# Rewriting of the gate-selection step generator on the Vector engine (`choose_steps`)

A Trainium2 kernel in raw Bass, reviewed for correctness before it was run.

## The reference

~~~python
import numpy as np
import jax
import jax.numpy as jnp
def _softmax(x, axis=-1):
    return jax.nn.softmax(x, axis=axis)
def _gelu(x):
    return jax.nn.gelu(x, approximate=True)
def _silu(x):
    return jax.nn.silu(x)
def _sigmoid(x):
    return jax.nn.sigmoid(x)
def _layernorm(x, axis=-1, eps=1e-05):
    m = jnp.mean(x, axis=axis, keepdims=True)
    v = jnp.var(x, axis=axis, keepdims=True)
    return (x - m) / jnp.sqrt(v + eps)
def _scatter_add(tgt, idx, src, axis=0):
    return tgt.at[idx].add(src)
def _segment_sum(src, seg, n):
    return jax.ops.segment_sum(src, seg, n)
kernel_name = 'mk_audio_tower_d1_tok_audfeat768_r4_790319'
def setup_inputs(seed: int=0):
    np.random.seed(seed)
    _w = jnp.asarray
    def _rec_inputs():
        import jax
        import jax.numpy as jnp
        _rk = jax.random.key(seed)
        x = -4.65018e-05 + 0.999886 * jax.random.normal(jax.random.fold_in(_rk, 1), (64, 125, 192), jnp.float32)
        return x
    x = _rec_inputs()
    def _L0_tok_setup():
        import jax, jax.numpy as jnp
        import numpy as np
        key = jax.random.key(seed)
        ks = jax.random.split(key, 8)
        B, S, TD, DM = (16, 1024, 192, 192)
        s = 0.02
        return {'text_embeddings': jax.random.normal(ks[0], (B, S, TD), jnp.float32), 'W_w': jax.random.normal(ks[1], (DM, TD), jnp.float32) * s, 'W_b': jax.random.normal(ks[2], (DM,), jnp.float32) * s, 'b': jnp.zeros((DM,), jnp.float32), 'V_w': jax.random.normal(ks[3], (1, DM), jnp.float32) * s, 'V_b': jax.random.normal(ks[4], (1,), jnp.float32) * s, 'P_w': jax.random.normal(ks[5], (DM, TD), jnp.float32) * s, 'P_b': jax.random.normal(ks[6], (DM,), jnp.float32) * s, 'patch_len': 4, 'stride': 2}
    _L0_tok_all = _L0_tok_setup()
    _L0_tok_in = {k: v for k, v in _L0_tok_all.items() if k in ('W_w', 'W_b', 'b', 'V_w', 'V_b', 'P_w', 'P_b')}
    del _L0_tok_all
    def _L0_attn_setup():
        import jax, jax.numpy as jnp
        import numpy as np
        MAX_DIST = 100
        def _pos_bias(rel_emb, length):
            emb_sum = rel_emb[..., 0].sum(axis=-1)
            pos = jnp.arange(length)
            rel = pos[None, :] - pos[:, None]
            idx = jnp.clip(rel, -(MAX_DIST - 1), MAX_DIST - 1) + MAX_DIST - 1
            return emb_sum[:, idx]
        key = jax.random.key(seed)
        ks = jax.random.split(key, 6)
        b, s, e, h, d = (4, 512, 192, 8, 96)
        return {'x': jax.random.normal(ks[0], (b, s, e), dtype=jnp.float32), 'w_q': jax.random.normal(ks[1], (h, e, d), dtype=jnp.float32) * 0.02, 'w_k': jax.random.normal(ks[2], (h, e, d), dtype=jnp.float32) * 0.02, 'w_v': jax.random.normal(ks[3], (h, e, d), dtype=jnp.float32) * 0.02, 'w_o': jax.random.normal(ks[4], (h, d, e), dtype=jnp.float32) * 0.02, 'rel_emb': jax.random.normal(ks[5], (h, 2 * MAX_DIST - 1, d, 1), dtype=jnp.float32) * 0.02}
    _L0_attn_all = _L0_attn_setup()
    _L0_attn_in = {k: v for k, v in _L0_attn_all.items() if k in ('w_q', 'w_k', 'w_v', 'w_o', 'rel_emb')}
    del _L0_attn_all
    def _L0_ffn_setup():
        import jax, jax.numpy as jnp
        import numpy as np
        from jax import lax
        DIM = 192
        INTER = 128
        E = 8
        G = 4
        TOPK_G = 2
        TOPK = 2
        ROUTE_SCALE = 1.0
        def _gate(x2, gate_weight, gate_bias):
            T = x2.shape[0]
            scores = jax.nn.sigmoid(x2 @ gate_weight.T)
            s = scores + gate_bias
            sv = s.reshape(T, G, E // G)
            top2, _ = lax.top_k(sv, 2)
            group_scores = top2.sum(-1)
            _, gidx = lax.top_k(group_scores, TOPK_G)
            gmask = jnp.zeros((T, G), bool).at[jnp.arange(T)[:, None], gidx].set(True)
            masked = jnp.where(gmask[:, :, None], sv, -jnp.inf).reshape(T, E)
            _, idx = lax.top_k(masked, TOPK)
            w = jnp.take_along_axis(scores, idx, axis=1)
            w = w / (w.sum(-1, keepdims=True) + 1e-06) * ROUTE_SCALE
            return (w, idx)
        key = jax.random.key(seed)
        ks = jax.random.split(key, 9)
        s = 1.0 / np.sqrt(DIM)
        si = 1.0 / np.sqrt(INTER)
        return {'x': jax.random.normal(ks[0], (4, 1024, DIM), jnp.float32), 'gate_weight': jax.random.uniform(ks[1], (E, DIM), jnp.float32, -s, s), 'gate_bias': jnp.zeros((E,), jnp.float32), 'w1': jax.random.uniform(ks[2], (E, INTER, DIM), jnp.float32, -s, s), 'w2': jax.random.uniform(ks[3], (E, DIM, INTER), jnp.float32, -si, si), 'w3': jax.random.uniform(ks[4], (E, INTER, DIM), jnp.float32, -s, s), 'sw1': jax.random.uniform(ks[5], (INTER, DIM), jnp.float32, -s, s), 'sw2': jax.random.uniform(ks[6], (DIM, INTER), jnp.float32, -si, si), 'sw3': jax.random.uniform(ks[7], (INTER, DIM), jnp.float32, -s, s)}
    _L0_ffn_all = _L0_ffn_setup()
    _L0_ffn_in = {k: v for k, v in _L0_ffn_all.items() if k in ('gate_weight', 'gate_bias', 'w1', 'w2', 'w3', 'sw1', 'sw2', 'sw3')}
    del _L0_ffn_all
    return {'x': x, 'L0_tok_W_w': _L0_tok_in['W_w'], 'L0_tok_W_b': _L0_tok_in['W_b'], 'L0_tok_b': _L0_tok_in['b'], 'L0_tok_V_w': _L0_tok_in['V_w'], 'L0_tok_V_b': _L0_tok_in['V_b'], 'L0_tok_P_w': _L0_tok_in['P_w'], 'L0_tok_P_b': _L0_tok_in['P_b'], 'L0_attn_w_q': _L0_attn_in['w_q'], 'L0_attn_w_k': _L0_attn_in['w_k'], 'L0_attn_w_v': _L0_attn_in['w_v'], 'L0_attn_w_o': _L0_attn_in['w_o'], 'L0_attn_rel_emb': _L0_attn_in['rel_emb'], 'L0_ffn_gate_weight': _L0_ffn_in['gate_weight'], 'L0_ffn_gate_bias': _L0_ffn_in['gate_bias'], 'L0_ffn_w1': _L0_ffn_in['w1'], 'L0_ffn_w2': _L0_ffn_in['w2'], 'L0_ffn_w3': _L0_ffn_in['w3'], 'L0_ffn_sw1': _L0_ffn_in['sw1'], 'L0_ffn_sw2': _L0_ffn_in['sw2'], 'L0_ffn_sw3': _L0_ffn_in['sw3']}
def reference(x, L0_tok_W_w, L0_tok_W_b, L0_tok_b, L0_tok_V_w, L0_tok_V_b, L0_tok_P_w, L0_tok_P_b, L0_attn_w_q, L0_attn_w_k, L0_attn_w_v, L0_attn_w_o, L0_attn_rel_emb, L0_ffn_gate_weight, L0_ffn_gate_bias, L0_ffn_w1, L0_ffn_w2, L0_ffn_w3, L0_ffn_sw1, L0_ffn_sw2, L0_ffn_sw3):
    import jax
    import jax.numpy as jnp
    def _L0_tok_ref(text_embeddings, W_w, W_b, b, V_w, V_b, P_w, P_b, patch_len, stride):
        import jax, jax.numpy as jnp
        import numpy as np
        B, S, TD = text_embeddings.shape
        A = jnp.tanh(jnp.einsum('bst,dt->bsd', text_embeddings, W_w) + W_b + b)
        scores = jnp.einsum('bsd,od->bso', A, V_w)[..., 0] + V_b[0]
        starts = jnp.arange(0, S - patch_len + 1, stride)
        idx = starts[:, None] + jnp.arange(patch_len)
        sw = scores[:, idx]
        w = jax.nn.softmax(sw, axis=-1)
        xw = text_embeddings[:, idx]
        attended = jnp.einsum('bpl,bplt->bpt', w, xw)
        return jnp.einsum('bpt,dt->bpd', attended, P_w) + P_b
    def _L0_attn_ref(x, w_q, w_k, w_v, w_o, rel_emb):
        import jax, jax.numpy as jnp
        import numpy as np
        MAX_DIST = 100
        def _pos_bias(rel_emb, length):
            emb_sum = rel_emb[..., 0].sum(axis=-1)
            pos = jnp.arange(length)
            rel = pos[None, :] - pos[:, None]
            idx = jnp.clip(rel, -(MAX_DIST - 1), MAX_DIST - 1) + MAX_DIST - 1
            return emb_sum[:, idx]
        b, s, e = x.shape
        d = w_q.shape[-1]
        q = jnp.einsum('bse,hed->bhsd', x, w_q)
        k = jnp.einsum('bse,hed->bhsd', x, w_k)
        v = jnp.einsum('bse,hed->bhsd', x, w_v)
        scale = d ** (-0.5)
        logits = jnp.einsum('bhqd,bhkd->bhqk', q, k) * scale
        logits = logits + _pos_bias(rel_emb, s)[None]
        attn = jax.nn.softmax(logits, axis=-1)
        ctx = jnp.einsum('bhqk,bhkd->bhqd', attn, v)
        return jnp.einsum('bhsd,hde->bse', ctx, w_o)
    def _L0_ffn_ref(x, gate_weight, gate_bias, w1, w2, w3, sw1, sw2, sw3):
        import jax, jax.numpy as jnp
        import numpy as np
        from jax import lax
        DIM = 192
        INTER = 128
        E = 8
        G = 4
        TOPK_G = 2
        TOPK = 2
        ROUTE_SCALE = 1.0
        def _gate(x2, gate_weight, gate_bias):
            T = x2.shape[0]
            scores = jax.nn.sigmoid(x2 @ gate_weight.T)
            s = scores + gate_bias
            sv = s.reshape(T, G, E // G)
            top2, _ = lax.top_k(sv, 2)
            group_scores = top2.sum(-1)
            _, gidx = lax.top_k(group_scores, TOPK_G)
            gmask = jnp.zeros((T, G), bool).at[jnp.arange(T)[:, None], gidx].set(True)
            masked = jnp.where(gmask[:, :, None], sv, -jnp.inf).reshape(T, E)
            _, idx = lax.top_k(masked, TOPK)
            w = jnp.take_along_axis(scores, idx, axis=1)
            w = w / (w.sum(-1, keepdims=True) + 1e-06) * ROUTE_SCALE
            return (w, idx)
        B, S, D = x.shape
        x2 = x.reshape(-1, D)
        T = x2.shape[0]
        weights, indices = _gate(x2, gate_weight, gate_bias)
        cw = jnp.zeros((T, E), x.dtype).at[jnp.arange(T)[:, None], indices].add(weights)
        h1 = jnp.einsum('td,eid->tei', x2, w1)
        h3 = jnp.einsum('td,eid->tei', x2, w3)
        h = jax.nn.silu(h1) * h3
        y = jnp.einsum('tei,edi,te->td', h, w2, cw)
        z = jax.nn.silu(x2 @ sw1.T) * (x2 @ sw3.T) @ sw2.T
        return (y + z).reshape(B, S, D)
    h = _L0_tok_ref(x, L0_tok_W_w, L0_tok_W_b, L0_tok_b, L0_tok_V_w, L0_tok_V_b, L0_tok_P_w, L0_tok_P_b, 4, 2)
    h = h + _L0_attn_ref(_layernorm(h, axis=-1), L0_attn_w_q, L0_attn_w_k, L0_attn_w_v, L0_attn_w_o, L0_attn_rel_emb)
    h = h + _L0_ffn_ref(_layernorm(h, axis=-1), L0_ffn_gate_weight, L0_ffn_gate_bias, L0_ffn_w1, L0_ffn_w2, L0_ffn_w3, L0_ffn_sw1, L0_ffn_sw2, L0_ffn_sw3)
    return h
_drawn_inputs = setup_inputs
def setup_inputs(seed=0):
    import zlib
    import numpy as np
    out = dict(_drawn_inputs(seed))
    spreads = {'L0_tok_b': (0.0, 0.494), 'L0_ffn_gate_bias': (0.0, 0.1)}
    factors = {'L0_tok_W_b': 6.144}
    for name, (base, spread) in spreads.items():
        noise = np.random.default_rng([zlib.crc32(name.encode()), seed]).standard_normal(out[name].shape)
        drawn = base * np.exp(spread * noise) if base else spread * noise
        out[name] = jnp.asarray(drawn.astype(out[name].dtype))
    for name, factor in factors.items():
        out[name] = (out[name] * factor).astype(out[name].dtype)
    return out
~~~

## The kernel before

This version passed the check below.

Parts that the change does not touch are left out, as marked.

~~~python
import concourse.bass as bass
from concourse import mybir
from contextlib import ExitStack
FP32 = mybir.dt.float32
F32R = mybir.dt.float32r
ALU = mybir.AluOpType
ACT = mybir.ActivationFunctionType
AX = mybir.AxisListType.X
B, S, D = 64, 125, 192
NP = (S - 4) // 2 + 1
H, DH = 8, 96
E, INTER = 8, 128
GB = 4
NG = B // GB
PAIRS = GB // 2
TT = 2 * NP
GT = GB * NP
DA, DB = 128, D - 128
LO = 64
KS = LO + NP
HP = H // 2
LN_EPS = 1e-5
BIG = 1.5e38
# ... lines 24 to 34 left out
def audio_tower_kernel(nc, x, xT, tok_wT, tok_bias, tok_v, tok_vb, tok_pT, tok_pb, wqT, wkT, wvT, wo, rel, gate_w,
                       gate_b, w1T, w3T, w2T, sw1T, sw3T, sw2T, c_ident, c_band, c_diag, c_flip, c_pick, c_lt4,
                       c_lt8, out):
    scratch = nc.dram_tensor("bias_sums", [H, 2 * NP], FP32, kind="Internal")
    ctx = ExitStack()
    with ctx:
        def sb(name, shape, dt=FP32, where=ctx):
            return where.enter_context(nc.sbuf_tensor(name, shape, dt))
        def sem(name):
            return ctx.enter_context(nc.semaphore(name))
# ... lines 45 to 59 left out
        v_row, vb_col = sb("v_row", [S, D]), sb("vb_col", [S, 1])
        pb_row, gb_row = sb("pb_row", [TT, D]), sb("gb_row", [TT, E])
        ident = sb("ident", [128, 128])
        ident_r = sb("ident_r", [S, S], F32R)
# ... lines 64 to 66 left out
        pick_raw, pick = sb("pick_raw", [40, E, 128]), sb("pick", [40, E, 128], F32R)
        lt4, lt8 = sb("lt4", [TT, 16]), sb("lt8", [TT, 64])
        ones = sb("ones", [128, 128])
        minus_half = sb("minus_half", [TT, PAIRS])
# ... lines 71 to 96 left out
        x2_b2, x2_blo = sb("x2_b2", [2 * DB, GT], F32R), sb("x2_blo", [DB, GT], F32R)
        g_tanh, g_sig, g_sb = (sb("g_tanh", [TT, PAIRS * E]), sb("g_sig", [TT, PAIRS, E]), sb("g_sb", [TT, PAIRS, E]))
        g_grp, g_rank4, g_sel4 = (sb("g_grp", [TT, PAIRS, 4]), sb("g_rank4", [TT, PAIRS, 4]), sb("g_sel4", [TT, PAIRS, 4]))
        g_cmp4, g_eq4 = sb("g_cmp4", [TT, PAIRS, 16]), sb("g_eq4", [TT, PAIRS, 16])
        g_msk = sb("g_msk", [TT, PAIRS, E])
        g_cmp8, g_eq8 = sb("g_cmp8", [TT, PAIRS, 64]), sb("g_eq8", [TT, PAIRS, 64])
        g_rank8, g_w = sb("g_rank8", [TT, PAIRS, E]), sb("g_w", [TT, PAIRS, E])
        g_sum, g_rec = sb("g_sum", [TT, PAIRS]), sb("g_rec", [TT, PAIRS])
        g_cw = sb("g_cw", [TT, PAIRS, E])
        cwT = sb("cwT", [40, GT], F32R)
        act = [sb(f"act{n}", [INTER, 2, GT]) for n in range(2)]
# ... lines 108 to 122 left out
        bank = {n: ctx.enter_context(nc.psum_tensor(f"bank_{n}", [128, 512], FP32))
# ... lines 124 to 148 left out
        x2_mm, x2_hi, x2_lo = signal("x2_mm", 1), signal("x2_hi", 3), signal("x2_lo", 2)
        g_mm, g_th = signal("g_mm", 1), signal("g_th", 1)
        GATE_STEPS = 21
        g_step = signal("g_step", GATE_STEPS)
        cwt_mm, cwt_hi, cwt_lo = signal("cwt_mm", 1), signal("cwt_hi", 1), signal("cwt_lo", 1)
        cw_mm, w_ok = signal("cw_mm", HP), signal("w_ok", HP)
        up_mm, tanh_ok, u_ok, v_ok, hid_hi, hid_lo = (
# ... lines 156 to 158 left out
        def unit(u):
            return (1, slice(E, E + 1)) if u == 0 else (2, slice(2 * u - 2, 2 * u))
        class Section:
            def __init__(self, i, key):
# ... lines 163 to 169 left out
        LOOP = 3
# ... lines 171 to 177 left out
        Z_TILES = [(0, 0), (0, 1), (0, 2), (1, 2), (1, 0), (1, 1)]
        NORM_ON_VECTOR = (0, 1)
        UNITS = HP + 1
        USES = {}
# ... lines 182 to 189 left out
        for u in range(1, UNITS):
            USES["up", u] = ("logit" if u == 3 else "up", "f", u_ok, u + 1)
            USES["gate_up", u] = ("gate_up", "f", v_ok, u + 1)
        USES["o", 1] = ("probT", "a", h2_ok, 2)
        for n, (b, k) in enumerate([("logit", 1), ("ca", 2), ("probT", 4), ("cb", 6), ("gate_up", 7), ("up", 8)]):
            USES["z", n] = (b, "t", z_lo, k)
        for name, b, stage, sig, k in [
                (("score", 0), "s0", "t", a_tanh, 1), (("x2", 0), "s1", "f", x2_lo, 2),
                (("score", 1), "s1", "t", a_tanh, 2), (("y", 0), "s0", "y", out_ok, 1), (("gate", 0), "s1", "f", g_th, 1),
                (("scT", 0), "s0", "t", nm, 1), (("y", 1), "s1", "y", out_ok, 2), (("band", 0), "s0", "t", band_in, 1),
                (("mix", 0), "s1", "t", rden, 1), (("cwT", 0), "s0", "f", cwt_lo, 1), (("cw", 0), "s0", "f", w_ok, 1),
# ... lines 201 to 203 left out
        def free(pe, sec, name):
            order = [u for u in USES if USES[u][0] == USES[name][0]]
            here = [(sec, u) for u in order[:order.index(name)]]
            before = [(Section(sec.i - 1, sec.key - 1), u) for u in order] if sec.key >= 0 else []
            for where, u in reversed(before + here):
                _, stage, sig, k = USES[u]
# ... lines 210 to 214 left out
        UP_CHUNKS = 3
        SMALL_LOADS, LATE_LOADS = 5, 7
        PRODUCTS = [(k, hp, c0, cn) for k in range(2) for hp in range(HP) for c0, cn in ((0, DA), (DA, DB))]
        PREP_BANKS = ["logit", "probT", "ca", "cb", "up", "gate_up"]
        block = ctx.enter_context(nc.Block())
        @block.sync
        def _(sp):
# ... lines 222 to 246 left out
            def body(s):
                if s.y:
                    sp.wait_ge(*out_ok.at(s.yg, 2))
                    dst = out[bass.ds(s.yg * GB, GB), :, :].rearrange("(t b) p d -> (b p) t d", b=2)
                    sp.dma_start(dst, out_sb[:, :, :]).then_inc(out_sent.sem, 16)
                if s.t and s.key < NG - 2:
                    sp.wait_ge(*mix_mm.at(s.tg, 1))
                    load_x(s.tg + 1)
                if s.t:
                    sp.wait_ge(*xn_hi_ok.at(s.tg, 1))
                    sp.wait_ge(*xn_lo_ok.at(s.tg, 1))
                    if s.a:
                        sp.wait_ge(*cb_mm.at(s.ag, GB))
                    else:
                        sp.wait_ge(p_fill, 6)
                    for par in range(2):
# ... lines 263 to 269 left out
        def _(pe):
# ... lines 271 to 367 left out
            def experts(s, u, kind):
                if u == 0:
# ... lines 370 to 372 left out
                    last = hidden(E, 1, kind, at(("up", 0))[:, kind * GT:(kind + 1) * GT])
                else:
                    name = (("up", u), ("gate_up", u))[kind]
                    free(pe, s, name)
# ... lines 377 to 387 left out
            def down_proj(s, t):
# ... lines 389 to 393 left out
                order = [E, *range(E)]
                for n, e in enumerate(order):
                    if t == 0 and n == E - 1:
                        pe.wait_ge(*hid_lo.at(s.yg, UNITS))
                    if n:
# ... lines 399 to 414 left out
            def z_tiles(s, n):
# ... lines 416 to 422 left out
                for e in range(2):
                    hp, tile = (2 * half + kind, e) if kind < 2 else (2 * half + e, 2)
                    w = [q[:, hp, tile, :] for q in (qk_a[0], qk_a[1], qk_b)]
                    o = dst[:, e * GT:(e + 1) * GT]
# ... lines 427 to 432 left out
            def weights_transpose(s):
                free(pe, s, ("cwT", 0))
                pe.wait_ge(*g_step.at(s.fg, GATE_STEPS))
                for t in range(PAIRS):
                    last = nc.tensor.transpose(at(("cwT", 0))[0:E, t * TT:(t + 1) * TT], g_cw[:, t, :], ident[0:TT, 0:TT])
                last.then_inc(cwt_mm.sem, 1)
            def score_transpose(s):
                free(pe, s, ("scT", 0))
# ... lines 441 to 571 left out
        def _(ac):
# ... lines 573 to 586 left out
            def product_highs(first, end):
                for n in range(first, end):
# ... lines 589 to 592 left out
                    if k == 0:
                        dst = (qk_a[0][:, hp] if c0 == 0 else qk_b[0:DB, hp])
                        copy(dst[:, 0:2, :], src[:, :, 0:DA], DH ** -0.5)
                        copy(dst[:, 2, :].rearrange("p (h e) -> p h e", h=2), src[:, :, DA:D], DH ** -0.5)\
                            .then_inc(p_hi, 1)
                    elif c0 == 0:
                        copy(vo_a[0][:, hs, :], src).then_inc(p_hi, 1)
                    else:
                        copy(vo_b[0][0:DB, hp, :], src[:, 0, :])
                        copy(vo_b[0][DB:2 * DB, hp, :], src[:, 1, :]).then_inc(p_hi, 1)
# ... lines 603 to 619 left out
            def prob_hi(s, j):
# ... lines 621 to 623 left out
                elif s.key > 0:
                    ac.wait_ge(*cb_mm.at(s.ag - 1, GB))
                else:
                    ac.wait_ge(p_fill, 6)
                copy(probT[0:NP, :], bank["probT"][0:NP, 0:H * NP]).then_inc(pt_hi.sem, 1)
            def context_hi(s, j):
                pb = j % 2
                if s.key == 0 and j == 0:
                    ac.wait_ge(p_lo, 23)
                if pb == 0:
# ... lines 634 to 644 left out
            def hidden_hi(s, j):
                if j:
                    ac.wait_ge(*w_ok.at(s.fg, j))
                else:
                    ac.wait_ge(*v_ok.at(s.fg, 1))
                n, es = unit(j)
                if s.key == 1 and j == 0:
                    ac.wait_ge(p_lo, 27)
                copy(hid[0][:, es, :], act[j % 2][:, 0:n, :]).then_inc(hid_hi.sem, 1)
# ... lines 654 to 677 left out
            def z_high(s, n):
# ... lines 679 to 681 left out
                if kind < 2:
                    h0 = 4 * half + 2 * kind
                    copy(z_a[0][:, :, h0:h0 + 2, :].rearrange("p b h k -> p h b k"),
                         src[:, 0:2 * GT].rearrange("p (h b k) -> p h b k", h=2, b=GB)).then_inc(z_hi.sem, 1)
                else:
                    for par in range(2):
                        copy(z_b[0:DB, :, 4 * half + par:4 * half + 4:2, :].rearrange("p b h k -> p h b k"),
# ... lines 689 to 698 left out
            def body(s):
# ... lines 700 to 718 left out
                if s.f:
                    ac.wait_ge(*g_mm.at(s.fg, 1))
                    if s.key > 1:
                        ac.wait_ge(*g_step.at(s.fg - 1, 1))
                    nc.scalar.activation(g_tanh[:, :], at(("gate", 0))[0:TT, 0:PAIRS * E], ACT.Tanh, scale=0.5)\
                        .then_inc(g_th.sem, 1)
                    gate_tanh(s, 0)
                if s.a:
# ... lines 727 to 732 left out
                if s.f:
# ... lines 734 to 736 left out
                    if s.y:
                        ac.wait_ge(*out_ok.at(s.yg, 2))
                    else:
                        ac.wait_ge(*h2_ok.at(s.fg, 2))
                    copy(h2_res[:, :, :], h2[:, :, :]).then_inc(h2_kept.sem, 1)
# ... lines 742 to 766 left out
                if s.f:
                    ac.wait_ge(*cwt_mm.at(s.fg, 1))
                    if s.key > 1:
                        ac.wait_ge(*cw_mm.at(s.fg - 1, HP))
                    else:
                        ac.wait_ge(p_fill, 6)
                    copy(cwT[0:E, :], at(("cwT", 0))[0:E, 0:GT]).then_inc(cwt_hi.sem, 1)
# ... lines 774 to 801 left out
        def _(ve):
            v = nc.vector
            def low(out_, src, hi):
                return v.tensor_tensor(out_, src, hi.bitcast(FP32), ALU.subtract)
            v.memset(ones[:, :], 1.0).then_inc(p_fill, 1)
            v.memset(minus_half[:, :], -0.5).then_inc(p_fill, 1)
# ... lines 808 to 812 left out
            ve.wait_ge(d_rel, 16)
            v.tensor_reduce(rel_sum[:, :], rel_raw, axis=AX, op=ALU.add).then_inc(p_rel, 1)
            ve.wait_ge(d_ident, 16)
            v.tensor_copy(ident_r[:, :], ident[0:S, 0:S])
            ve.wait_ge(d_small, 16 * SMALL_LOADS)
            v.tensor_copy(band_mask[:, :], band_raw[:, :]).then_inc(p_const, 1)
            def product_lows(first, end):
                for n in range(first, end):
                    k, hp, c0, cn = PRODUCTS[n]
                    src = bank[PREP_BANKS[n % 6]][0:cn, 0:2 * D].rearrange("p (h e) -> p h e", h=2)
                    ve.wait_ge(p_hi, n + 1)
                    hs = slice(2 * hp, 2 * hp + 2)
                    if k == 0:
                        hi, lo = ((qk_a[0][:, hp], qk_a[1][:, hp]) if c0 == 0 else
                                  (qk_b[0:DB, hp], qk_b[DB:2 * DB, hp]))
                        for o_, i_, h_ in ((lo[:, 0:2, :], src[:, :, 0:DA], hi[:, 0:2, :]),
                                           (lo[:, 2, :].rearrange("p (h e) -> p h e", h=2), src[:, :, DA:D],
                                            hi[:, 2, :].rearrange("p (h e) -> p h e", h=2))):
                            last = v.scalar_tensor_tensor(out=o_, in0=i_, scalar=DH ** -0.5, in1=h_.bitcast(FP32),
                                                          op0=ALU.mult, op1=ALU.subtract)
                        last.then_inc(p_lo, 1)
                    elif c0 == 0:
                        low(vo_a[1][:, hs, :], src, vo_a[0][:, hs, :]).then_inc(p_lo, 1)
                    else:
                        low(vo_b[1][0:DB, hp, :], src[:, 0, :], vo_b[0][0:DB, hp, :])
                        low(vo_b[1][DB:2 * DB, hp, :], src[:, 1, :], vo_b[0][DB:2 * DB, hp, :]).then_inc(p_lo, 1)
            def bias_low():
                ve.wait_ge(p_hi, 17)
                low(bias[LO:KS, :, :], bias_raw[:, :, :], bias[0:NP, :, :]).then_inc(p_lo, 1)
                ve.wait_ge(d_late, 16 * LATE_LOADS)
                v.tensor_copy(flip[:, :], flip_raw[:, :])
                v.tensor_copy(pick[:, :, :], pick_raw[:, :, :]).then_inc(p_const, 1)
            def up_lows(first, end):
                for c in range(first, end):
                    es = slice(3 * c, 3 * c + 3)
                    ve.wait_ge(p_hi, 18 + 2 * c)
                    low(up_a[1][:, es], r_up_a[:, es], up_a[0][:, es]).then_inc(p_lo, 1)
                    ve.wait_ge(p_hi, 19 + 2 * c)
                    low(up_b[DB:2 * DB, es], r_up_b[:, es], up_b[0:DB, es]).then_inc(p_lo, 1)
            def other_lows():
                for c in range(UP_CHUNKS):
                    es = slice(3 * c, 3 * c + 3)
                    ve.wait_ge(p_hi, 24 + c)
                    low(down[1][:, es], r_down[:, es], down[0][:, es]).then_inc(p_lo, 1)
                ve.wait_ge(p_hi, 27)
                low(gw_a[1][:, :], gw_raw_a[:, :], gw_a[0][:, :])
                low(gw_b[DB:2 * DB, :], gw_raw_b[:, :], gw_b[0:DB, :]).then_inc(p_lo, 1)
            def norm_stats(s, g, t, src, st, mv, src_ok, st_ok, mv_ok):
                ve.wait_ge(*src_ok.at(g, t + 1))
                v.bn_stats(st[:, t, :], src[:, t, :]).then_inc(st_ok.sem, 1)
                ve.wait_ge(*st_ok.at(g, t + 1))
                v.memset(wait_cell[:, :], 0.0)
                v.bn_aggr(mv[:, t, :], st[:, t, :]).then_inc(mv_ok.sem, 1)
            def norm_eps(s, g, mv, veps, mv_ok, ve_ok):
                ve.wait_ge(*mv_ok.at(g, 2))
                v.tensor_scalar(veps[:, :], mv[:, :, 1], LN_EPS, None, ALU.add).then_inc(ve_ok.sem, 1)
            def norm_apply(s, g, src, mv, rs, dst, rs_ok, ok):
                ve.wait_ge(*rs_ok.at(g, 1))
                for t in range(PAIRS):
                    v.tensor_scalar(dst[:, t, :], src[:, t, :], mv[:, t, 0:1], rs[:, t:t + 1], ALU.subtract, ALU.mult)\
                        .then_inc(ok.sem, 1)
            def prob_lo(s, j):
                ve.wait_ge(*pt_hi.at(s.ag, j + 1))
                low(probT[LO:KS, :], bank["probT"][0:NP, 0:H * NP], probT[0:NP, :]).then_inc(pt_lo.sem, 1)
            def context_lo(s, j):
                pb = j % 2
                ve.wait_ge(*ca_hi.at(s.ag, j + 1))
                low(c_a[1][:, :, pb, :], bank["ca"][:, 0:H * NP].rearrange("p (h q) -> p h q", h=H),
                    c_a[0][:, :, pb, :]).then_inc(ca_lo.sem, 1)
                ve.wait_ge(*cb_hi.at(s.ag, 2 * j + 2))
                src = bank["cb"][0:DB, 0:H * NP].rearrange("p (h two q) -> p h two q", h=HP, two=2)
                for par in range(2):
                    p = slice(par * DB, (par + 1) * DB)
                    low(c_b[1][p, :, pb, :], src[:, :, par, :], c_b[0][p, :, pb, :]).then_inc(cb_lo.sem, 1)
            def gate_product(s, j):
                n = unit(j)[0]
                a = act[j % 2][:, 0:n, :].rearrange("p e t -> p (e t)")
                ve.wait_ge(*tanh_ok.at(s.fg, j + 1))
                v.scalar_tensor_tensor(out=a, in0=a, scalar=1.0, in1=at(("up", j))[:, 0:n * GT], op0=ALU.add,
                                       op1=ALU.mult).then_inc(u_ok.sem, 1)
                ve.wait_ge(*u_ok.at(s.fg, j + 1))
                other = bank["gate_up"][:, 0:n * GT] if n == 2 else bank["gate_up"][:, GT:2 * GT]
                v.scalar_tensor_tensor(out=a, in0=a, scalar=0.5, in1=other, op0=ALU.mult, op1=ALU.mult)\
                    .then_inc(v_ok.sem, 1)
            def weigh(s, u):
                a = act[u % 2][:, :, :].rearrange("p e t -> p (e t)")
                ve.wait_ge(*v_ok.at(s.fg, u + 1))
                ve.wait_ge(*cw_mm.at(s.fg, u))
                v.tensor_tensor(a, a, at(("cw", u - 1))[:, 0:2 * GT], ALU.mult).then_inc(w_ok.sem, 1)
            def residual(s, t):
                g = s.ag
                ve.wait_ge(*o_mm.at(g, t + 1))
                if t == 0:
                    ve.wait_ge(*h1_kept.at(g, 1))
                    if s.key > 0:
                        ve.wait_ge(*h2_kept.at(g - 1, 1))
                v.tensor_tensor(h2[:, t, :], at(("o", t))[0:TT, 0:D], h1_res[:, t, :], ALU.add).then_inc(h2_part.sem, 1)
                ve.wait_ge(*h2_part.at(g, t + 1))
                v.tensor_tensor(h2[:, t, :], at(("o", t))[0:TT, D:2 * D], h2[:, t, :], ALU.add).then_inc(h2_ok.sem, 1)
                norm_stats(s, g, t, h2, st2, mv2, h2_ok, st2_ok, mv2_ok)
            def emit(s, t):
                ve.wait_ge(*y_mm.at(s.yg, t + 1))
                if t == 0:
                    ve.wait_ge(*h2_kept.at(s.yg, 1))
                    if s.key > 2:
                        ve.wait_ge(*out_sent.at(s.yg - 1, 16))
                v.tensor_tensor(out_sb[:, t, :], at(("y", t))[0:TT, 0:D], h2_res[:, t, :], ALU.add)\
                    .then_inc(out_part.sem, 1)
                ve.wait_ge(*out_part.at(s.yg, t + 1))
                v.tensor_tensor(out_sb[:, t, :], at(("y", t))[0:TT, D:2 * D], out_sb[:, t, :], ALU.add)\
                    .then_inc(out_ok.sem, 1)
            def x_low(b, sig_hi, sig, g, xa, xb2, xblo):
                ve.wait_ge(*sig_hi.at(g, 3))
                low(xa[1][:, :], b[:, 0:GT], xa[0][:, :]).then_inc(sig.sem, 1)
                low(xblo[:, :], b[0:DB, GT:2 * GT], xb2[0:DB, :]).then_inc(sig.sem, 1)
            def z_low(s, n):
                half, kind = Z_TILES[n]
                src = at(("z", n))
                ve.wait_ge(*z_hi.at(s.tg, USES["z", n][3]))
                if kind < 2:
                    h0 = 4 * half + 2 * kind
                    low(z_a[1][:, :, h0:h0 + 2, :].rearrange("p b h k -> p h b k"),
                        src[:, 0:2 * GT].rearrange("p (h b k) -> p h b k", h=2, b=GB),
                        z_a[0][:, :, h0:h0 + 2, :].rearrange("p b h k -> p h b k")).then_inc(z_lo.sem, 1)
                else:
                    for par in range(2):
                        hs = slice(4 * half + par, 4 * half + 4, 2)
                        low(z_b[DB:2 * DB, :, hs, :].rearrange("p b h k -> p h b k"),
                            src[par * DB:(par + 1) * DB, 0:2 * GT].rearrange("p (h b k) -> p h b k", h=2, b=GB),
                            z_b[0:DB, :, hs, :].rearrange("p b h k -> p h b k")).then_inc(z_lo.sem, 1)
            def choose_steps(s):
                g = s.fg
                pairs = g_sb[:, :, :].rearrange("p t (g two) -> p t g two", two=2)
                masked = g_msk[:, :, :].rearrange("p t (g two) -> p t g two", two=2)
                def rank(val, cmp, eq, below, res, m):
                    vj = val[:, :, :].unsqueeze(2).to_broadcast([TT, PAIRS, m, m])
                    vi = val[:, :, :].unsqueeze(3).to_broadcast([TT, PAIRS, m, m])
                    c4, e4 = (q[:, :, :].rearrange("p t (i j) -> p t i j", i=m) for q in (cmp, eq))
                    lo = below[:, :].unsqueeze(1).to_broadcast([TT, PAIRS, m * m])
                    yield lambda: v.tensor_tensor(c4, vj, vi, ALU.is_gt)
                    yield lambda: v.tensor_tensor(e4, vj, vi, ALU.is_equal)
                    yield lambda: v.tensor_tensor(eq[:, :, :], eq[:, :, :], lo, ALU.mult)
                    yield lambda: v.tensor_tensor(cmp[:, :, :], cmp[:, :, :], eq[:, :, :], ALU.add)
                    yield lambda: v.tensor_reduce(res[:, :, :], c4, axis=AX, op=ALU.add)
                def all_steps():
                    yield lambda: v.tensor_scalar(g_sig[:, :, :].rearrange("p t e -> p (t e)"), g_tanh[:, :], 0.5, 0.5,
                                                  ALU.mult, ALU.add)
                    yield lambda: v.tensor_tensor(g_sb[:, :, :], g_sig[:, :, :],
                                                  gb_row[:, :].unsqueeze(1).to_broadcast([TT, PAIRS, E]), ALU.add)
                    yield lambda: v.tensor_tensor(g_grp[:, :, :], pairs[:, :, :, 0], pairs[:, :, :, 1], ALU.add)
                    yield from rank(g_grp, g_cmp4, g_eq4, lt4, g_rank4, 4)
                    yield lambda: v.tensor_scalar(g_sel4[:, :, :], g_rank4[:, :, :], 2.0, 2 * BIG, ALU.is_lt, ALU.mult)
                    yield lambda: v.tensor_scalar(g_sel4[:, :, :], g_sel4[:, :, :], BIG, None, ALU.subtract)
                    yield lambda: v.tensor_tensor(masked, pairs,
                                                  g_sel4[:, :, :].unsqueeze(3).to_broadcast([TT, PAIRS, 4, 2]), ALU.min)
                    yield from rank(g_msk, g_cmp8, g_eq8, lt8, g_rank8, 8)
                    yield lambda: v.scalar_tensor_tensor(out=g_w[:, :, :], in0=g_rank8[:, :, :], scalar=2.0,
                                                         in1=g_sig[:, :, :], op0=ALU.is_lt, op1=ALU.mult)
                    yield lambda: v.tensor_reduce(g_sum[:, :], g_w[:, :, :], axis=AX, op=ALU.add)
                    yield lambda: v.tensor_scalar(g_sum[:, :], g_sum[:, :], 1e-6, None, ALU.add)
                    yield lambda: v.reciprocal(g_rec[:, :], g_sum[:, :])
                    yield lambda: v.tensor_tensor(g_cw[:, :, :], g_w[:, :, :],
                                                  g_rec[:, :].unsqueeze(2).to_broadcast([TT, PAIRS, E]), ALU.mult)
                for n, step in enumerate(all_steps()):
                    if n == 0:
                        ve.wait_ge(*g_th.at(g, 1))
                    else:
                        ve.wait_ge(*g_step.at(g, n))
                    if n == GATE_STEPS - 1 and s.key > 1:
                        ve.wait_ge(*cwt_mm.at(g - 1, 1))
                    step().then_inc(g_step.sem, 1)
                    yield
            def logit_max(s, j):
                lg = bank["logit"][0:NP, 0:H * NP].rearrange("p (h k) -> p h k", h=H)
                ve.wait_ge(*l_mm.at(s.ag, j + 1))
                v.tensor_reduce(row_max[:, :], lg, axis=AX, op=ALU.max).then_inc(mx_ok.sem, 1)
                ve.wait_ge(*mx_ok.at(s.ag, j + 1))
                if j >= 2:
                    ve.wait_ge(*pt_mm.at(s.ag, j - 1))
                elif s.key > 0:
                    ve.wait_ge(*pt_mm.at(s.ag - 1, j + 3))
                v.tensor_tensor(prob[j % 2][:, :, :], lg, row_max[:, :].unsqueeze(2).to_broadcast([NP, H, NP]),
                                ALU.subtract).then_inc(sub_ok.sem, 1)
            def prob_sum(s, j):
                ve.wait_ge(*exp_ok.at(s.ag, j + 1))
                v.tensor_reduce(row_sum[:, :], prob[j % 2][:, :, :], axis=AX, op=ALU.add).then_inc(sum_ok.sem, 1)
                ve.wait_ge(*sum_ok.at(s.ag, j + 1))
                if j:
                    ve.wait_ge(*pn_ok.at(s.ag, j))
                elif s.key > 0:
                    ve.wait_ge(*pn_ok.at(s.ag - 1, GB))
                v.reciprocal(row_rec[:, :], row_sum[:, :]).then_inc(rec_ok.sem, 1)
                if j in NORM_ON_VECTOR:
                    ve.wait_ge(*rec_ok.at(s.ag, j + 1))
                    q = prob[j % 2][:, :, :]
                    v.tensor_tensor(q, q, row_rec[:, :].unsqueeze(2).to_broadcast([NP, H, NP]), ALU.mult)\
                        .then_inc(pn_ok.sem, 1)
            def score_sum(s):
                ve.wait_ge(*av.at(s.tg, 1))
                v.tensor_reduce(score_raw[:, :], tanh_sb[:, :, :], axis=AX, op=ALU.add).then_inc(sc_raw.sem, 1)
                ve.wait_ge(*sc_raw.at(s.tg, 1))
                v.tensor_scalar(score[:, :], score_raw[:, :], vb_col[:, 0:1], None, ALU.add).then_inc(sc.sem, 1)
            def window_max(s):
                ve.wait_ge(*scT.at(s.tg, 1))
                win = bass.AP(at(("scT", 0)), 0, [[512, GB], [2, NP], [1, 4]])
                v.tensor_reduce(neg_max[:, :], win, axis=AX, op=ALU.max, negate=True).then_inc(nm.sem, 1)
                ve.wait_ge(*nm.at(s.tg, 1))
                v.tensor_tensor(max_diag[:, :, :], diag_mask[:, :, :],
                                neg_max[:, :].unsqueeze(1).to_broadcast([GB, GB, NP]), ALU.mult).then_inc(nmd.sem, 1)
            def band_exponent(s):
                ve.wait_ge(*band_mm.at(s.tg, 1))
                v.tensor_tensor(band[:, :, :], at(("band", 0))[0:S, 0:GT].rearrange("p (b q) -> p b q", b=GB),
                                score[:, :].unsqueeze(2).to_broadcast([S, GB, NP]), ALU.add).then_inc(band_in.sem, 1)
            def body(s):
                steps = choose_steps(s) if s.f else iter(())
                def gate(n):
                    for _ in range(n):
                        next(steps, None)
                if s.f:
                    x_low(at(("x2", 0)), x2_hi, x2_lo, s.fg, x2_a, x2_b2, x2_blo)
                if s.a:
                    logit_max(s, 0)
                if s.key == 0:
                    other_lows()
                if s.a:
                    prob_sum(s, 0)
                if s.y:
                    emit(s, 0)
                if s.a:
                    prob_lo(s, 0)
                    logit_max(s, 1)
                if s.key < 0:
                    product_lows(0, 4)
                if s.t:
                    score_sum(s)
                if s.key < 0:
                    product_lows(4, 6)
                if s.a:
                    prob_sum(s, 1)
                if s.f:
                    gate_product(s, 0)
                if s.a:
                    context_lo(s, 0)
                gate(1)
                if s.a:
                    prob_lo(s, 1)
                gate(1)
                if s.a:
                    logit_max(s, 2)
                gate(2)
                if s.t:
                    window_max(s)
                if s.key < 0:
                    product_lows(6, 8)
                gate(1)
                if s.a:
                    prob_sum(s, 2)
                gate(2)
                if s.a:
                    context_lo(s, 1)
                if s.f:
                    gate_product(s, 1)
                gate(1)
                if s.y:
                    emit(s, 1)
                gate(2)
                if s.t:
                    band_exponent(s)
                if s.key < 0:
                    product_lows(8, 12)
                gate(2)
                if s.a:
                    prob_lo(s, 2)
                gate(1)
                gate(2)
                if s.a:
                    logit_max(s, 3)
                gate(2)
                if s.a:
                    residual(s, 0)
                if s.t:
                    ve.wait_ge(*mix_sb.at(s.tg, 2))
                    v.reciprocal(band_rden[:, :], at(("mix", 0))[0:TT, 2 * GT:2 * GT + PAIRS]).then_inc(rden.sem, 1)
                if s.a:
                    prob_sum(s, 3)
                gate(2)
                if s.a:
                    context_lo(s, 2)
                gate(GATE_STEPS)
                if s.key < 0:
                    product_lows(12, 16)
                    bias_low()
                if s.t:
                    ve.wait_ge(*p_mm2.at(s.tg, 1))
                    ve.wait_ge(*rden.at(s.tg, 1))
                    if s.key >= 0:
                        ve.wait_ge(*h1_kept.at(s.tg - 1, 1))
                    for t in range(PAIRS):
                        v.scalar_tensor_tensor(out=h1[:, t, :], in0=at(("proj", 0))[0:TT, t * D:(t + 1) * D],
                                               scalar=band_rden[:, t:t + 1], in1=pb_row[:, :], op0=ALU.mult,
                                               op1=ALU.add).then_inc(h1_ok.sem, 1)
                if s.t:
                    for t in range(PAIRS):
# ... lines 1116 to 1162 left out
        def _(po):
            p = nc.gpsimd
            for dst, src in ((flip_raw[:, :], c_flip), (pick_raw[:, :, :], c_pick),
                             (lt4[:, :], c_lt4.partition_broadcast(TT)), (lt8[:, :], c_lt8.partition_broadcast(TT)),
                             (gb_row[:, :], gate_b.partition_broadcast(TT)),
                             (gw_raw_a[:, :], gate_w[0:DA, :]), (gw_raw_b[:, :], gate_w[DA:D, :])):
                po.dma_start(dst, src).then_inc(d_late, 16)
# ... lines 1170 to 1173 left out
            def hidden_lo(s, j):
                n, es = unit(j)
                po.wait_ge(*hid_hi.at(s.fg, j + 1))
                p.tensor_tensor(hid[1][:, es, :], act[j % 2][:, 0:n, :], hid[0][:, es, :].bitcast(FP32),
                                ALU.subtract).then_inc(hid_lo.sem, 1)
            def body(s):
                for j in range(GB):
                    if s.a and j not in NORM_ON_VECTOR:
                        po.wait_ge(*rec_ok.at(s.ag, j + 1))
                        q = prob[j % 2][:, :, :]
                        p.tensor_tensor(q, q, row_rec[:, :].unsqueeze(2).to_broadcast([NP, H, NP]), ALU.mult)\
                            .then_inc(pn_ok.sem, 1)
                    if s.t and j == 0:
                        po.wait_ge(*a_tanh.at(s.tg, 2))
                        p.tensor_tensor(tanh_sb[:, :, :], tanh_sb[:, :, :],
                                        v_row[:, :].unsqueeze(1).to_broadcast([S, GB, D]), ALU.mult).then_inc(av.sem, 1)
                    if s.f and j == 2:
                        hidden_lo(s, 0)
                if s.t:
# ... lines 1193 to 1198 left out
                if s.t:
                    po.wait_ge(*xn_hi_ok.at(s.tg, 1))
                    if s.key >= 0:
                        po.wait_ge(*xc_moved.at(s.tg - 1, 96))
                    p.tensor_tensor(xn_half[1][:, :, :], xn1[:, :, :], xn_half[0][:, :, :].bitcast(FP32), ALU.subtract)\
                        .then_inc(xn_lo_ok.sem, 1)
                if s.f:
# ... lines 1206 to 1208 left out
def kernel(x, L0_tok_W_w, L0_tok_W_b, L0_tok_b, L0_tok_V_w, L0_tok_V_b, L0_tok_P_w, L0_tok_P_b, L0_attn_w_q,
# ... lines 1210 to 1212 left out
    import concourse.bacc as bacc
    from concourse.bass_utils import run_bass_kernel_spmd
    def put(a):
        return np.ascontiguousarray(np.asarray(a))
    x = put(x)
    n = np.arange
    ident = np.eye(128, dtype=np.float32)
    off = n(S)[:, None] - 2 * n(NP)[None, :]
    band = np.where((off >= 0) & (off < 4), 0.0, -1e30).astype(np.float32)
    diag = np.repeat(np.eye(GB, dtype=np.float32)[:, :, None], NP, axis=2)
    flip = np.zeros((KS, NP), np.float32)
    flip[n(NP), NP - 1 - n(NP)] = 1.0
# ... lines 1225 to 1227 left out
    pick[32 + n(E), n(E), :] = 1.0
    below = lambda m: (n(m)[None, :] < n(m)[:, None]).astype(np.float32).reshape(-1)
    arrays = {
        "x": x, "xT": put(x.reshape(B * S, D).T),
# ... lines 1232 to 1241 left out
        "c_ident": ident, "c_band": put(np.tile(band, (1, GB))), "c_diag": put(diag), "c_flip": flip, "c_pick": pick,
        "c_lt4": put(below(4)), "c_lt8": put(below(8)),
    }
    nc = bacc.Bacc("TRN2", target_bir_lowering=False, num_devices=1)
    feeds, args = {}, []
    for name, a in arrays.items():
        feeds[f"in_{name}"] = a
        args.append(nc.dram_tensor(f"in_{name}", a.shape, mybir.dt.from_np(a.dtype), kind="ExternalInput").ap())
    out = nc.dram_tensor("out", (B, NP, D), FP32, kind="ExternalOutput").ap()
# ... lines 1251 to 1253 left out
~~~

## The change

The change restates the expert-selection steps of the gate as straight generator code. Each step now writes its own wait, its Vector instruction, its `g_step` increment and a `yield`, in place of a list of lambdas driven by one `enumerate` loop. A helper `after(k)` names the count a step waits for, and `rank` takes its first step number `k`. `body` still draws the 21 steps through `gate(n)`, interleaved with the other Vector work.

~~~diff
--- before.py
+++ after.py
@@ -943,46 +943,76 @@
             def choose_steps(s):
                 g = s.fg
                 pairs = g_sb[:, :, :].rearrange("p t (g two) -> p t g two", two=2)
                 masked = g_msk[:, :, :].rearrange("p t (g two) -> p t g two", two=2)
-                def rank(val, cmp, eq, below, res, m):
+                def after(k):
+                    if k == 0:
+                        ve.wait_ge(*g_th.at(g, 1))
+                    else:
+                        ve.wait_ge(*g_step.at(g, k))
+                def rank(k, val, cmp, eq, below, res, m):
                     vj = val[:, :, :].unsqueeze(2).to_broadcast([TT, PAIRS, m, m])
                     vi = val[:, :, :].unsqueeze(3).to_broadcast([TT, PAIRS, m, m])
                     c4, e4 = (q[:, :, :].rearrange("p t (i j) -> p t i j", i=m) for q in (cmp, eq))
                     lo = below[:, :].unsqueeze(1).to_broadcast([TT, PAIRS, m * m])
-                    yield lambda: v.tensor_tensor(c4, vj, vi, ALU.is_gt)
-                    yield lambda: v.tensor_tensor(e4, vj, vi, ALU.is_equal)
-                    yield lambda: v.tensor_tensor(eq[:, :, :], eq[:, :, :], lo, ALU.mult)
-                    yield lambda: v.tensor_tensor(cmp[:, :, :], cmp[:, :, :], eq[:, :, :], ALU.add)
-                    yield lambda: v.tensor_reduce(res[:, :, :], c4, axis=AX, op=ALU.add)
-                def all_steps():
-                    yield lambda: v.tensor_scalar(g_sig[:, :, :].rearrange("p t e -> p (t e)"), g_tanh[:, :], 0.5, 0.5,
-                                                  ALU.mult, ALU.add)
-                    yield lambda: v.tensor_tensor(g_sb[:, :, :], g_sig[:, :, :],
-                                                  gb_row[:, :].unsqueeze(1).to_broadcast([TT, PAIRS, E]), ALU.add)
-                    yield lambda: v.tensor_tensor(g_grp[:, :, :], pairs[:, :, :, 0], pairs[:, :, :, 1], ALU.add)
-                    yield from rank(g_grp, g_cmp4, g_eq4, lt4, g_rank4, 4)
-                    yield lambda: v.tensor_scalar(g_sel4[:, :, :], g_rank4[:, :, :], 2.0, 2 * BIG, ALU.is_lt, ALU.mult)
-                    yield lambda: v.tensor_scalar(g_sel4[:, :, :], g_sel4[:, :, :], BIG, None, ALU.subtract)
-                    yield lambda: v.tensor_tensor(masked, pairs,
-                                                  g_sel4[:, :, :].unsqueeze(3).to_broadcast([TT, PAIRS, 4, 2]), ALU.min)
-                    yield from rank(g_msk, g_cmp8, g_eq8, lt8, g_rank8, 8)
-                    yield lambda: v.scalar_tensor_tensor(out=g_w[:, :, :], in0=g_rank8[:, :, :], scalar=2.0,
-                                                         in1=g_sig[:, :, :], op0=ALU.is_lt, op1=ALU.mult)
-                    yield lambda: v.tensor_reduce(g_sum[:, :], g_w[:, :, :], axis=AX, op=ALU.add)
-                    yield lambda: v.tensor_scalar(g_sum[:, :], g_sum[:, :], 1e-6, None, ALU.add)
-                    yield lambda: v.reciprocal(g_rec[:, :], g_sum[:, :])
-                    yield lambda: v.tensor_tensor(g_cw[:, :, :], g_w[:, :, :],
-                                                  g_rec[:, :].unsqueeze(2).to_broadcast([TT, PAIRS, E]), ALU.mult)
-                for n, step in enumerate(all_steps()):
-                    if n == 0:
-                        ve.wait_ge(*g_th.at(g, 1))
-                    else:
-                        ve.wait_ge(*g_step.at(g, n))
-                    if n == GATE_STEPS - 1 and s.key > 1:
-                        ve.wait_ge(*cwt_mm.at(g - 1, 1))
-                    step().then_inc(g_step.sem, 1)
+                    after(k)
+                    v.tensor_tensor(c4, vj, vi, ALU.is_gt).then_inc(g_step.sem, 1)
                     yield
+                    after(k + 1)
+                    v.tensor_tensor(e4, vj, vi, ALU.is_equal).then_inc(g_step.sem, 1)
+                    yield
+                    after(k + 2)
+                    v.tensor_tensor(eq[:, :, :], eq[:, :, :], lo, ALU.mult).then_inc(g_step.sem, 1)
+                    yield
+                    after(k + 3)
+                    v.tensor_tensor(cmp[:, :, :], cmp[:, :, :], eq[:, :, :], ALU.add).then_inc(g_step.sem, 1)
+                    yield
+                    after(k + 4)
+                    v.tensor_reduce(res[:, :, :], c4, axis=AX, op=ALU.add).then_inc(g_step.sem, 1)
+                    yield
+                after(0)
+                v.tensor_scalar(g_sig[:, :, :].rearrange("p t e -> p (t e)"), g_tanh[:, :], 0.5, 0.5, ALU.mult, ALU.add)\
+                    .then_inc(g_step.sem, 1)
+                yield
+                after(1)
+                v.tensor_tensor(g_sb[:, :, :], g_sig[:, :, :], gb_row[:, :].unsqueeze(1).to_broadcast([TT, PAIRS, E]),
+                                ALU.add).then_inc(g_step.sem, 1)
+                yield
+                after(2)
+                v.tensor_tensor(g_grp[:, :, :], pairs[:, :, :, 0], pairs[:, :, :, 1], ALU.add).then_inc(g_step.sem, 1)
+                yield
+                yield from rank(3, g_grp, g_cmp4, g_eq4, lt4, g_rank4, 4)
+                after(8)
+                v.tensor_scalar(g_sel4[:, :, :], g_rank4[:, :, :], 2.0, 2 * BIG, ALU.is_lt, ALU.mult)\
+                    .then_inc(g_step.sem, 1)
+                yield
+                after(9)
+                v.tensor_scalar(g_sel4[:, :, :], g_sel4[:, :, :], BIG, None, ALU.subtract).then_inc(g_step.sem, 1)
+                yield
+                after(10)
+                v.tensor_tensor(masked, pairs, g_sel4[:, :, :].unsqueeze(3).to_broadcast([TT, PAIRS, 4, 2]), ALU.min)\
+                    .then_inc(g_step.sem, 1)
+                yield
+                yield from rank(11, g_msk, g_cmp8, g_eq8, lt8, g_rank8, 8)
+                after(16)
+                v.scalar_tensor_tensor(out=g_w[:, :, :], in0=g_rank8[:, :, :], scalar=2.0, in1=g_sig[:, :, :],
+                                       op0=ALU.is_lt, op1=ALU.mult).then_inc(g_step.sem, 1)
+                yield
+                after(17)
+                v.tensor_reduce(g_sum[:, :], g_w[:, :, :], axis=AX, op=ALU.add).then_inc(g_step.sem, 1)
+                yield
+                after(18)
+                v.tensor_scalar(g_sum[:, :], g_sum[:, :], 1e-6, None, ALU.add).then_inc(g_step.sem, 1)
+                yield
+                after(19)
+                v.reciprocal(g_rec[:, :], g_sum[:, :]).then_inc(g_step.sem, 1)
+                yield
+                after(20)
+                if s.key > 1:
+                    ve.wait_ge(*cwt_mm.at(g - 1, 1))
+                v.tensor_tensor(g_cw[:, :, :], g_w[:, :, :], g_rec[:, :].unsqueeze(2).to_broadcast([TT, PAIRS, E]),
+                                ALU.mult).then_inc(g_step.sem, 1)
+                yield
             def logit_max(s, j):
                 lg = bank["logit"][0:NP, 0:H * NP].rearrange("p (h k) -> p h k", h=H)
                 ve.wait_ge(*l_mm.at(s.ag, j + 1))
                 v.tensor_reduce(row_max[:, :], lg, axis=AX, op=ALU.max).then_inc(mx_ok.sem, 1)
~~~

## The check

The check is the build for the chip, then a run in the instruction-level simulator with its race detector on. The run must end, and the outputs must be finite and agree with the reference within bounds. The ways it can end:

A. it passes
B. a data race: two accesses to the same memory (SBUF, PSUM or DRAM) that nothing orders, a PSUM bank conflict among them
C. a semaphore race: a wait that different increments can meet, or an increment or clear that is not ordered with a wait and can change what the wait sees
D. deadlock or hang: instructions wait on each other for ever, whether the build finds the cycle, the simulator stops, or the run times out
E. NaN or inf turns up in an output or on the way
F. wrong values: finite, but they differ from the reference by more than the check allows
G. a read of memory that was never written or still holds another tile's data, or an access out of bounds
H. the build refuses the kernel: no space, an operand or instruction that the hardware rules do not allow, or a check of the builder such as low-precision accumulation
I. the chip stops the program with an error

## The review, before the run

**Scope.** The one hunk rewrites `choose_steps`. Buffers, semaphores, constants and the other engines' blocks are untouched. The question is whether the emitted Vector stream has changed: order, waits, operands, increments.

**Step numbering.** The old loop waited `g_th.at(g, 1)` for n = 0 and `g_step.at(g, n)` otherwise. The new numbers are:
- 0, 1, 2 for `g_sig`, `g_sb`, `g_grp`.
- `rank(3, ...)` uses `after(3)` to `after(7)`.
- 8, 9, 10 for the two `g_sel4` steps and `masked`.
- `rank(11, ...)` uses `after(11)` to `after(15)`.
- 16 to 20 for `g_w`, the sum, the epsilon, the reciprocal and `g_cw`.

That is 3 + 5 + 3 + 5 + 5 = 21 steps, equal to `GATE_STEPS = 21`. Before `after(k)`, exactly k increments of this section have been issued, so no wait exceeds what was produced and none is weaker than before. A single slip here would stall the engine or drop an ordering; none is present.

**Increments.** All 16 written instructions in the outer body carry `.then_inc(g_step.sem, 1)` where they stand alone (11 outside `rank`), and so do the five inside `rank`, which runs twice: 11 + 10 = 21. PE's `pe.wait_ge(*g_step.at(s.fg, GATE_STEPS))` is met once per section, and the cumulative base for the next section is unchanged.

**Generator behaviour.** Every instruction is followed by one `yield`, so one `next(steps, None)` emits one step, as before. `body` asks for 19 steps before `gate(GATE_STEPS)`, which emits steps 19 and 20 and then gets the default `None`. No instruction sits after the last `yield`, or shares an interval with another. `choose_steps` was already a generator, so `g = s.fg` is read equally late. `after` closes over `g`, and `rank`'s `k` is its own parameter. No lambda captured a loop variable, so removing them changes no binding.

**The additional wait.** `if s.key > 1: ve.wait_ge(*cwt_mm.at(g - 1, 1))` still follows the step-20 wait and precedes the write of `g_cw`. PE's transposes of the previous group's `g_cw` therefore finish before it is overwritten.

**Same-engine hazards.** Consecutive DVE operations do not by themselves make a read-after-write safe, as the Trainium skill's VectorE page says. Each dependent step here still waits on its predecessor's completion, including the in-place `eq` and `cmp` updates and the `g_sum` chain. Reuse of `g_cmp4`, `g_eq8` and the rest in the next section is covered by the same cumulative count.

**Cross-engine buffers.** `g_tanh` is written by ScalarE, which waits `g_step.at(s.fg - 1, 1)` for s.key > 1; step 0 still makes that increment and is still its only reader. The constants `lt4`, `lt8` and `gb_row` arrive through `d_late`; `bias_low()` waits for `16 * LATE_LOADS` in the s.key < 0 section, ahead of any gate step. No PSUM operand appears in any step.

**Operands.** Compared one by one, all match the old lambdas, including `vj` on axis 2, `vi` on axis 3, and `c4` as the input of the reduce. `rank` receives `g_grp, g_cmp4, g_eq4, lt4, g_rank4, 4` and then the eight-wide set, as before. The generator expression in `rank` is unpacked at once.

**Numerics.** 2 * BIG = 3e38 stays below the fp32 maximum, and `min` with ±BIG stays finite. Ties are broken by lower index through `below`. The epsilon and `reciprocal` are unchanged.

**Least trusted place.** The hand-written numbers around the two `rank` calls, 3 to 8 and 11 to 16, deserve the least trust. Counting closes them: 3 + 5 = 8 and 11 + 5 = 16. The instruction stream is the same as in the version that passed.

Chances: A 97%, B 0.5%, C 0.5%, D 0.7%, E 0.2%, F 0.5%, G 0.2%, H 0.3%, I 0.1%.

Forecast: A

## The result

The version passed the check.

## Why

The version holds because the hunk emits the same Vector instruction stream as the version that passed. Only the Python that emits it was rewritten. That rests on reading the two texts against each other and on both passes. No run with a part left out is shown.

**Step numbers.** The old loop took its wait from `enumerate`, so the count could not disagree with the order. The new code writes each number by hand. Outside `rank` they are 0 to 2, 8 to 10 and 16 to 20. `rank(3, ...)` covers 3 to 7 and `rank(11, ...)` covers 11 to 15, which makes 21 steps for `GATE_STEPS = 21`.

Before `after(k)` the section has issued exactly k increments. If the second call had been `rank(12, ...)`, its first step would have waited for 12 when only 11 increments precede it, and the Vector engine would have stopped there for ever. If it had been `rank(10, ...)`, `after(10)` would have let the first comparison start without waiting for the `masked` write to `g_msk`. That is the kind of same-engine read-after-write which the Trainium skill's VectorE page reports as reading stale data when no semaphore stands between two consecutive operations. Neither slip was run.

**Increments.** There are 16 instructions in the text: 11 outside `rank` and 5 inside it, with `rank` drawn twice. That gives 11 + 10 = 21 increments of `g_step`. PE waits `pe.wait_ge(*g_step.at(s.fg, GATE_STEPS))` before it transposes `g_cw`. One lost `.then_inc(g_step.sem, 1)` would leave the next wait on `g_step` short: the next step's, or PE's if the lost one is step 20's.

**One yield per instruction.** `next(steps, None)` is meant to emit one step, because `body` places other work between the steps. The calls before `gate(GATE_STEPS)` ask for 1+1+2+1+2+1+2+2+1+2+2+2 = 19 steps, and the last call takes the remaining two. A missing `yield` between two steps would put both in one interval, each still behind its own wait. The placement would change, but not the order among the gate steps.

**The two waits before `g_cw`.** Step 20 keeps `after(20)` and then `if s.key > 1:` with `ve.wait_ge(*cwt_mm.at(g - 1, 1))`. The first orders the read of `g_rec`. The second keeps the write behind PE's transposes of the previous group's `g_cw`. Without the second, PE's read and the Vector write would have no direct order in the lines shown. What else might order them is not settled here.

**The handover of `g_tanh`.** ScalarE overwrites it after `ac.wait_ge(*g_step.at(s.fg - 1, 1))`. For that wait to cover the read, the first increment of a section must come from the instruction that reads `g_tanh` or from a later gate step. Step 0 is still the `g_sig` instruction and still makes that increment.

**Operands.** Every output, input, constant and ALU operation matches the old lambda. The masking constants stay finite, since 2 * BIG is 3e38.

The evidence does not settle whether each of the 21 waits is needed. The passing runs show that the full chain is sufficient for this check in the simulator. They do not show the speed of either version.

## On a chip

No chip run is shown, so behaviour there is not run; the instruction stream is the same as before by the code. The Trainium skill's VectorE page describes a known trn2 bug in which high-rate semaphore increments from one engine can deadlock another, and it advises kernels with dense completion increments from several engines to space them. This kernel puts increments on many of the instructions shown, and nothing shown says that the simulator models that bug.

## The review in hindsight

The forecast was right. The deciding step was the exact count in the paragraphs on step numbering and on generator behaviour: 3 + 5 + 3 + 5 + 5 = 21, and 19 steps drawn before `gate(GATE_STEPS)`. Both were closed by numbers.

One sentence is muddled: "All 16 written instructions in the outer body carry" an increment. The outer body holds 11 instructions, and 16 is the total once the five inside `rank` are added. The sum that follows, 11 + 10 = 21, is correct.

The line on reuse of `g_cmp4` and `g_eq8` is brief. Step 0 of a section waits on `g_th` alone. Its `after(1)`, with its cumulative count, already requires every step of the section before, so the comparison buffers, first written at steps 3 and 11, are covered. The conclusion stands.

## What to carry to other kernels

When a loop that derives its waits from a counter is unrolled into hand-written numbers, count the increments issued before each wait and compare. A number one too high can stall the engine, and one too low can drop an ordering. For helpers drawn more than once, check that start plus length equals the next written number. Check also that special waits, such as the one guarding reuse by another engine, still stand before the same instruction. Program order on one Vector engine does not by itself make a read-after-write safe, so keep a wait between dependent steps.
